# A change to a kernel

A Trainium2 kernel in raw Bass. Each change is traced through the code before it is run; then its result is given, and at the end why.

## The inputs

From the reference program:

~~~python
kernel_name = 'mk_macaron_d1_jaxref_r4_9c28f5'
_drawn_inputs = setup_inputs
def setup_inputs(seed: int=0):
    np.random.seed(seed)
    _w = jnp.asarray
    def _L0_attn_setup():
        import jax, jax.numpy as jnp
        import numpy as np
        E = 256
        HID = 256
        H = 16
        D = HID // H
        ROPE_BASE = 10000.0
        def _rope(t):
            S = t.shape[2]
            inv_freq = 1.0 / ROPE_BASE ** (jnp.arange(0, D, 2, dtype=jnp.float32) / D)
            ang = jnp.arange(S, dtype=jnp.float32)[:, None] * inv_freq[None, :]
            cos, sin = (jnp.cos(ang), jnp.sin(ang))
            t1, t2 = (t[..., 0::2], t[..., 1::2])
            r1 = t1 * cos - t2 * sin
            r2 = t1 * sin + t2 * cos
            return jnp.stack([r1, r2], axis=-1).reshape(t.shape).astype(t.dtype)
        key = jax.random.key(seed)
        ks = jax.random.split(key, 7)
        sc_in = 1.0 / np.sqrt(E)
        sc_hid = 1.0 / np.sqrt(HID)
        return {'x': jax.random.normal(ks[0], (2, 512, E), dtype=jnp.float32), 'Wq': jax.random.normal(ks[1], (HID, E), dtype=jnp.float32) * sc_in, 'Wk': jax.random.normal(ks[2], (HID, E), dtype=jnp.float32) * sc_in, 'Wv': jax.random.normal(ks[3], (HID, E), dtype=jnp.float32) * sc_in, 'bv': jax.random.normal(ks[4], (HID,), dtype=jnp.float32) * sc_in, 'Wo': jax.random.normal(ks[5], (E, HID), dtype=jnp.float32) * sc_hid, 'bo': jax.random.normal(ks[6], (E,), dtype=jnp.float32) * sc_hid}
    _L0_attn_in = _L0_attn_setup()
    def _L0_ffn_setup():
        import jax, jax.numpy as jnp
        import numpy as np
        import math
        BETA = 0.9
        THRESHOLD = 1.0
        NUM_STEPS = 5
        ALPHA = 2.0
        @jax.custom_vjp
        def spike_fn(u):
            return (u > 0).astype(u.dtype)
        def _spike_fwd(u):
            return (spike_fn(u), u)
        def _spike_bwd(u, g):
            s = jnp.pi / 2.0 * ALPHA * u
            return (g * (ALPHA / 2.0) / (1.0 + s * s),)
        spike_fn.defvjp(_spike_fwd, _spike_bwd)
        key = jax.random.key(seed)
        k1, k2, k3 = jax.random.split(key, 3)
        n_embd = 256
        x = jax.random.normal(k1, (4, 512, n_embd), dtype=jnp.float32)
        W_fc = jax.random.normal(k2, (4 * n_embd, n_embd), dtype=jnp.float32) / math.sqrt(n_embd)
        W_proj = jax.random.normal(k3, (n_embd, 4 * n_embd), dtype=jnp.float32) / math.sqrt(4 * n_embd)
        return {'x': x, 'W_fc': W_fc, 'W_proj': W_proj}
    _L0_ffn_in = _L0_ffn_setup()
    _d = {'L0_attn_x': _L0_attn_in['x'], 'L0_attn_Wq': _L0_attn_in['Wq'], 'L0_attn_Wk': _L0_attn_in['Wk'], 'L0_attn_Wv': _L0_attn_in['Wv'], 'L0_attn_bv': _L0_attn_in['bv'], 'L0_attn_Wo': _L0_attn_in['Wo'], 'L0_attn_bo': _L0_attn_in['bo'], 'L0_ffn_W_fc': _L0_ffn_in['W_fc'], 'L0_ffn_W_proj': _L0_ffn_in['W_proj']}
    _x0 = _d['L0_attn_x']
    _d['L0_attn_x'] = jax.random.normal(jax.random.fold_in(jax.random.key(seed), 1), (2, 2048, 256), dtype=_x0.dtype)
    del _x0
    return _d
def setup_inputs(seed=0):
    import zlib
    import numpy as np
    out = dict(_drawn_inputs(seed))
    spreads = {}
    factors = {}
    for name, (base, spread) in spreads.items():
        noise = np.random.default_rng([zlib.crc32(name.encode()), seed]).standard_normal(out[name].shape)
        drawn = base * np.exp(spread * noise) if base else spread * noise
        out[name] = jnp.asarray(drawn.astype(out[name].dtype))
    for name, factor in factors.items():
        out[name] = (out[name] * factor).astype(out[name].dtype)
    return out
~~~

## The kernel

This version passes the check below. Parts that the changes do not touch are left out, as marked.

~~~python
import concourse.bass as bass
from concourse import mybir
from contextlib import ExitStack
F32 = mybir.dt.float32
F32R = mybir.dt.float32r
BF16 = mybir.dt.bfloat16
ALU = mybir.AluOpType
ACT = mybir.ActivationFunctionType
AX = mybir.AxisListType
P = 128
E = 256
EC = E // P
F = 1024
FC = F // P
B = 2
S = 2048
TOK = B * S
CH = 512
T = CH // P
NC = TOK // CH
H = 16
D = 16
G = 4
NG = H // G
EPS = 1e-5
BETA = 0.9
THRESHOLD = 1.0
STEPS = 5
HB = 3
LAG = 2
QS, KS = (0, 0, 1, 1, 0, 2), (0, 1, 0, 1, 2, 0)
NT = len(QS)
KR = NT * D
KC = KR + 3
NEG = -3.0e38
def ffn_phase(nc, first, src, dst, w, io):
    tag = "a" if first else "c"
    with ExitStack() as ctx:
        def sb(name, shape, dt=F32):
            return ctx.enter_context(nc.sbuf_tensor(f"{name}_{tag}", shape, dt))
        def pb(name, shape, dt=F32):
            return ctx.enter_context(nc.psum_tensor(f"{name}_{tag}", shape, dt))
        def sem(name):
            return ctx.enter_context(nc.semaphore(f"{name}_{tag}"))
        PN = 3 * E if first else E
# ... lines 46 to 96 left out
        CONSTS = 16 * (4 if first else 2)
        SP = 3 * (STEPS - 1) + 1
        def rows(ap, c):
            return ap[bass.ds(c * CH, CH), :].rearrange("(t p) e -> p t e", p=P)
        def pipeline(eng, body):
            lo, hi, end = (3, NC - 1, NC + 2) if first else (2, NC - 1, NC + 1)
            def at(it, n):
                body(it, n + 1 < NC, n < NC, 1 <= n <= NC, first and n >= 2)
# ... lines 105 to 112 left out
        def _(sp):
            sp.dma_start(ident[:, :], w["ident"]).then_inc(s["const_in"], 16)
            sp.dma_start(bias[:, :], w["bv" if first else "bo"].partition_broadcast(P)).then_inc(s["const_in"], 16)
            if first:
                for tab, name in ((cosb, "cos"), (sinb, "sin")):
# ... lines 118 to 126 left out
            def body(it, pre, ffn, post, tail):
                if pre:
                    if first:
                        sp.wait_ge(s["pre_norm"], it + 1)
                    else:
                        sp.wait_ge(s["xb_done"], it + 1)
                        sp.wait_ge(s["a_T"], it + 1)
                        sp.dma_start(ain[:, :, :], rows(io["attn"], it + 1)).then_inc(s["a_in"], 16)
                    sp.dma_start(xin[:, :, :], rows(src, it + 1)).then_inc(s["x_in"], 16)
                if post:
                    m = it - 1
                    sp.wait_ge(s["sum_done"], m + 1)
                    sp.dma_start(rows(dst, m), xsum[:, :, :]).then_inc(s["sum_out"], 16)
                if first and ffn:
                    sp.dma_start(xres[:, :, :], rows(src, it)).then_inc(s["res_in"], 16)
                if tail:
                    j = it - 2
                    sp.wait_ge(s["fill_evac"], 6 * j + 6)
                    for a in range(3):
                        sp.dma_start(io["qkT"][a].rearrange("(k p) n -> p k n", p=P)[:, :, bass.ds(j * CH, CH)],
                                     qkT[:, a, :, :]).then_inc(s["qkT_out"], 16)
                if first and post:
                    sp.wait_ge(s["v_evac"], it)
                    sp.dma_start(rows(io["v"], it - 1), v[:, :, :]).then_inc(s["v_out"], 16)
# ... lines 151 to 169 left out
            def body(it, pre, ffn, post, tail):
                j = it - 2
                for f in range(FC):
                    if ffn:
                        n = it * FC + f
                        act.wait_ge(s["up_done"], n + 1)
                        if f >= 2 or post:
                            act.wait_ge(s["sq_done"], n - 1)
                        act.activation(relu[:, f % 2, :], ups[:, f % 2, :], ACT.Relu).then_inc(s["relu_done"], 1)
                        act.wait_ge(s["relu_done"], n + 1)
                        if f >= HB or post:
                            act.wait_ge(s["down_done"], n - HB + 1)
                        act.activation(h_hi[:, f % HB, :], relu[:, f % 2, :], ACT.Square).then_inc(s["hi_done"], 1)
                    if first and post and f == 3:
                        std("mid", it - 1, mln)
                    if first and pre and f == 4:
                        std("pre", it + 1, ln)
                    if tail and f == 4:
                        act.wait_ge(s["rope_done"], 2 * T * (j + 1))
                        act.wait_ge(s["fill_done"], 6 * j)
                        act.activation(parts[:, 0, :, :], rq[:, :, :], ACT.Copy).then_inc(s["p0_done"], 1)
                    if tail and f == 5:
                        act.wait_ge(s["rest_done"], j + 1)
                        act.activation(parts[:, 1, :, :], rest[:, :, :], ACT.Copy).then_inc(s["p1_done"], 1)
                    if first and post and f == 6:
                        act.wait_ge(s["qk_done"], T * (it - 1))
                        high("mid", it - 1, mT_hi)
                    if not first and pre and f == 3:
                        act.wait_ge(s["o_done"], it + 1)
                        act.wait_ge(s["a_T"], it + 2)
                        act.activation(mT_hi[:, :, :], tps[:, :, :], ACT.Copy).then_inc(s["a_hi"], 1)
                    if not first and pre and f == 6:
                        std("pre", it + 1, ln)
                if pre:
                    act.wait_ge(s["up_done"], FC * it + FC)
                    high("pre", it + 1, xT_hi)
                if tail:
                    parts_evac(j, 0)
                if ffn:
                    act.wait_ge(s["down_done"], FC * it + FC)
                    act.wait_ge(s["spike"], SP * it)
                    act.activation(y[:, :, :], yps[:, :, :], ACT.Copy).then_inc(s["y_evac"], 1)
                if tail:
                    for k in range(1, 6):
                        parts_evac(j, k)
                if first and post:
                    for t in range(T):
                        act.wait_ge(s["qk_done"], T * (it - 1) + t + 1)
                        if t == 0:
                            act.wait_ge(s["rope_done"], 2 * T * (it - 1))
                        act.activation(qk[:, t, :], gps[:, t % 2, :], ACT.Copy).then_inc(s["qk_evac"], 1)
# ... lines 221 to 232 left out
        def _(dve):
# ... lines 234 to 242 left out
            def norm(which, c, x, o, m, l):
# ... lines 244 to 255 left out
                for t in range(T):
                    last = dve.tensor_scalar(o[:, t, :], x[:, t, :], m[:, t, 0:1], l[:, 3, t:t + 1],
                                             ALU.subtract, ALU.mult)
                last.then_inc(s[which + "_norm"], 1)
            def low(which, c, hi, lo):
                dve.wait_ge(s[which + "_hi"], c + 1)
                dve.tensor_tensor(lo[:, :, :], tps[:, :, :], hi[:, :, :].bitcast(F32), ALU.subtract)\
                   .then_inc(s[which + "_evac"], 1)
            def spikes(c, k0, k1):
                for k in range(k0, k1):
# ... lines 266 to 278 left out
                    elif what == 1:
                        dve.scalar_tensor_tensor(out=mem[:, step % 2], in0=cur, scalar=sign * THRESHOLD,
                                                 in1=part[:, :, :], op0=above, op1=ALU.subtract)\
                           .then_inc(s["spike"], 1)
                    else:
                        dve.scalar_tensor_tensor(out=count[:, :, :], in0=mem[:, step % 2], scalar=-THRESHOLD,
                                                 in1=count[:, :, :], op0=ALU.is_lt, op1=ALU.add)\
                           .then_inc(s["spike"], 1)
            def sum_(c):
                dve.wait_ge(s["count_T"], c + 1)
                if first:
                    dve.wait_ge(s["res_in"], 16 * (c + 1))
                else:
                    dve.wait_ge(s["res_done"], c + 1)
                dve.wait_ge(s["sum_out"], 16 * c)
# ... lines 294 to 303 left out
            def body(it, pre, ffn, post, tail):
                j = it - 2
                for f in range(FC):
                    if ffn:
                        n = it * FC + f
                        dve.wait_ge(s["sq_done"], n + 1)
                        dve.wait_ge(s["hi_done"], n + 1)
                        if f >= HB or post:
                            dve.wait_ge(s["down_done"], n - HB + 1)
                        dve.tensor_tensor(h_lo[:, f % HB, :], hsq[:, f % 2, :], h_hi[:, f % HB, :].bitcast(F32),
                                          ALU.subtract).then_inc(s["lo_done"], 1)
                    if first:
                        if post and f == 2:
                            sum_(it - 1)
                            dve.wait_ge(s["sum_done"], it)
                            norm_stats("mid", it - 1, xsum, mstats, mmv, mln)
                        if post and f == 3:
                            norm("mid", it - 1, xsum, xm, mmv, mln)
                        if pre and f == 4:
                            dve.wait_ge(s["x_in"], 16 * (it + 2))
                            norm_stats("pre", it + 1, xin, stats, mv, ln)
                        if pre and f == 5:
                            norm("pre", it + 1, xin, xn, mv, ln)
                        if tail and f == 4:
                            dve.wait_ge(s["p0_done"], j + 1)
                            dve.tensor_tensor(rest[:, :, :], rq[:, :, :], parts[:, 0, :, :], ALU.subtract)\
                               .then_inc(s["rest_done"], 1)
                        if tail and f == 5:
                            dve.wait_ge(s["p1_done"], j + 1)
                            dve.tensor_tensor(parts[:, 2, :, :], rest[:, :, :], parts[:, 1, :, :], ALU.subtract)\
                               .then_inc(s["p2_done"], 1)
                        if post and f == 6:
                            low("mid", it - 1, mT_hi, mT_lo)
                    else:
                        if post and f < 5:
                            spikes(it - 1, 3 * f, min(3 * f + 3, SP))
                        if pre and f == 3:
                            low("a", it + 1, mT_hi, mT_lo)
                        if pre and f == 5:
                            attn_sum(it + 1)
                            norm_stats("pre", it + 1, x2, stats, mv, ln)
                        if pre and f == 6:
                            norm("pre", it + 1, x2, xn, mv, ln)
                        if post and f == 7:
                            sum_(it - 1)
                if pre:
                    low("pre", it + 1, xT_hi, xT_lo)
                if first and ffn:
                    spikes(it, 0, SP)
                if first and post:
                    dve.wait_ge(s["v_done"], it)
                    dve.wait_ge(s["v_out"], 16 * (it - 1))
                    dve.tensor_tensor(v[:, :, :], tps[:, :, :].rearrange("p c (t e) -> p (c t) e", e=E),
                                      bias[:, :].unsqueeze(1).broadcast_to([P, T, E]), ALU.add)\
                       .then_inc(s["v_evac"], 1)
            for i, (st, hi, lo) in enumerate(split):
                dve.wait_ge(s["w_hi"], i + 1)
                dve.tensor_tensor(lo, st, hi.bitcast(F32), ALU.subtract).then_inc(s["w_lo"], 1)
            if first:
                dve.wait_ge(s["x_in"], 16)
                norm_stats("pre", 0, xin, stats, mv, ln)
                norm("pre", 0, xin, xn, mv, ln)
            else:
                low("a", 0, mT_hi, mT_lo)
                attn_sum(0)
# ... lines 369 to 373 left out
        def _(pool):
            def rope(j, t):
# ... lines 376 to 378 left out
                def table(tab):
                    return tab[:, bass.ds(T * j + t, 1), :, :].rearrange("p o k i -> p (o k) i").unsqueeze(2)\
                        .broadcast_to([P, 2, H, D // 2])
                for n, (half, tab) in enumerate(((0, cosb), (1, sinb), (0, sinb), (1, cosb))):
                    pool.tensor_tensor(prod[:, n, :].rearrange("p (k h i) -> p k h i", k=2, h=H), x[:, :, :, :, half],
                                       table(tab), ALU.mult).then_inc(s["rope_mul"], 1)
# ... lines 385 to 407 left out
            def body(it, pre, ffn, post, tail):
                for f in range(FC):
                    if ffn:
                        n = it * FC + f
                        pool.wait_ge(s["relu_done"], n + 1)
                        if f >= 2 or post:
                            pool.wait_ge(s["lo_done"], n - 1)
                        pool.tensor_tensor(hsq[:, f % 2, :], relu[:, f % 2, :], relu[:, f % 2, :], ALU.mult)\
                            .then_inc(s["sq_done"], 1)
                    if tail and f < T:
                        rope(it - 2, f)
                    if not first and f == 0:
                        keep(it, ffn, post)
                    if not first and pre and f == 1:
                        add_bias(it + 1)
            pool.wait_ge(s["const_in"], CONSTS)
            if first:
                pool.wait_ge(s["w_lo"], 3)
            else:
                add_bias(0)
            pipeline(pool, body)
        @block.tensor
        def _(pe):
            def up(it, f, post):
                n = it * FC + f
                if f == 0:
                    pe.wait_ge(s["pre_evac"], it + 1)
                if f >= 2 or post:
                    pe.wait_ge(s["relu_done"], n - 1)
                for i, (wt, x, c) in enumerate([(a, b, c) for c in range(EC) for a, b in
                                                ((up_hi, xT_hi), (up_hi, xT_lo), (up_lo, xT_hi))]):
                    last = pe.matmul(ups[:, f % 2, :], wt[:, c, f * P:(f + 1) * P], x[:, c, :],
                                     start=(i == 0), stop=(i == 3 * EC - 1))
                last.then_inc(s["up_done"], 1)
            def down(it, f):
                if f == 0:
                    pe.wait_ge(s["y_evac"], it)
                pe.wait_ge(s["lo_done"], it * FC + f + 1)
                for c in range(EC):
                    for i, (wt, h) in enumerate(((down_hi, h_hi), (down_hi, h_lo), (down_lo, h_hi))):
                        last = pe.matmul(yps[:, c, :], wt[:, f, c * P:(c + 1) * P], h[:, f % HB, :],
                                         start=(f == 0 and i == 0), stop=(f == FC - 1 and i == 2))
                last.then_inc(s["down_done"], 1)
            def turn(x, done):
                for t in range(T):
                    for c in range(EC):
                        last = pe.transpose(tps[:, c, t * P:(t + 1) * P], x[:, t, c * P:(c + 1) * P], ident[:, :])
                last.then_inc(s[done], 1)
            def count_turn(c, pre):
                pe.wait_ge(s["spike"], SP * (c + 1))
# ... lines 458 to 462 left out
                for t in range(T):
                    for k in range(EC):
                        last = pe.transpose(gpsb[0][:, t * E + k * P:t * E + (k + 1) * P],
                                            count[:, k, t * P:(t + 1) * P], identb[:, :])
                last.then_inc(s["count_T"], 1)
            def fill(j, k, post=False):
                if k == 0:
# ... lines 470 to 474 left out
                for b in range(2):
                    blk = 2 * (k % 2) + b
                    for t in range(T):
                        last = pe.transpose(gpsb[k % 2][:, b * CH + t * P:b * CH + (t + 1) * P],
                                            parts[:, k // 2, t, blk * P:(blk + 1) * P], identb[:, :])
                last.then_inc(s["fill_done"], 1)
            def project(out, t, c0, c1):
                for i, (wt, x, c) in enumerate([(a, b, c) for c in range(EC) for a, b in
                                                ((proj_hi, mT_hi), (proj_hi, mT_lo), (proj_lo, mT_hi))]):
                    last = pe.matmul(out, x[:, c, t * P:(t + 1) * P], wt[:, c, c0:c1],
                                     start=(i == 0), stop=(i == 3 * EC - 1))
                return last
            def attn_turn(c):
                pe.wait_ge(s["a_in"], 16 * (c + 1))
                pe.wait_ge(s["pre_evac"], c)
                turn(ain, "a_T")
            def attn_out(c, post):
# ... lines 492 to 494 left out
                for t in range(T):
                    last = project(gps[:, t // 2, (t % 2) * E:(t % 2 + 1) * E], t, 0, E)
                last.then_inc(s["o_done"], 1)
            def body(it, pre, ffn, post, tail):
                j, m = it - 2, it - 1
                for f in range(FC):
                    if ffn:
                        up(it, f, post)
                    if first and post and f == 2:
                        count_turn(m, pre)
                    if first and post and f == 5:
                        pe.wait_ge(s["mid_norm"], it)
                        pe.wait_ge(s["v_evac"], m)
                        if ffn:
                            pe.wait_ge(s["pre_evac"], it + 1)
                        turn(xm, "mid_T")
                    if not first and pre and f == 2:
                        attn_turn(it + 1)
                    if not first and pre and f == 4:
                        attn_out(it + 1, post)
                    if not first and post and f == 6:
                        count_turn(m, pre)
                    if ffn and f >= LAG:
                        down(it, f - LAG)
                if pre:
                    pe.wait_ge(s["pre_norm"], it + 2)
                    if first:
                        pe.wait_ge(s["mid_evac"], it)
                    else:
                        pe.wait_ge(s["a_evac"], it + 2)
                    turn(xn, "pre_T")
                if ffn:
                    down(it, FC - 2)
                if tail:
                    fill(j, 0, post)
                if ffn:
                    down(it, FC - 1)
                if tail:
                    fill(j, 1)
                if first and post:
                    pe.wait_ge(s["mid_evac"], it)
                    if pre:
                        pe.wait_ge(s["pre_evac"], it + 2)
                    for t in range(T):
                        last = project(tps[:, t // 2, (t % 2) * E:(t % 2 + 1) * E], t, 2 * E, 3 * E)
                        if tail and t % 2 == 1:
                            fill(j, 2 + t // 2)
                    last.then_inc(s["v_done"], 1)
                    if tail:
                        fill(j, 4)
                        fill(j, 5)
                    for t in range(T):
                        if t < 2:
                            if tail:
                                pe.wait_ge(s["fill_evac"], 6 * j + 5 + t)
                        else:
                            pe.wait_ge(s["qk_evac"], T * m + t - 1)
                        if t == 0:
                            pe.wait_ge(s["sum_done"], it)
                        project(gps[:, t % 2, :], t, 0, 2 * E).then_inc(s["qk_done"], 1)
                elif tail:
                    for k in range(2, 6):
                        fill(j, k)
            pe.wait_ge(s["const_in"], CONSTS)
            pe.wait_ge(s["identb_ok"], 1)
            pe.wait_ge(s["w_lo"], 3)
            if not first:
                attn_turn(0)
                attn_out(0, False)
# ... lines 564 to 566 left out
def attention_phase(nc, w, io):
    with ExitStack() as ctx:
        def sb(name, shape, dt=F32):
            return ctx.enter_context(nc.sbuf_tensor(name, shape, dt))
        def pb(name, shape, dt=F32):
            return ctx.enter_context(nc.psum_tensor(name, shape, dt))
        def sem(name):
            return ctx.enter_context(nc.semaphore(name))
        KB = S // P
        NJ = S // CH
        PAIRS = B * NG // 2
        PBUF = 4
        VW = 32
        qT = [sb(f"qT{p}", [P, NJ, G, CH], BF16) for p in range(2)]
        kT = [sb(f"kT{p}", [P, G, S], BF16) for p in range(2)]
        v_in = [sb(f"v_in{p}", [P, KB, G * D]) for p in range(2)]
# ... lines 583 to 585 left out
        mask, maskb = sb("mask_b", [P, P]), sb("maskb", [P, P], BF16)
        maxes = sb("maxes", [P, G, T, NJ])
        negmax, negrest = sb("negmax", [P, G * T]), sb("negrest", [P, G * T])
        negparts = sb("negparts", [P, P // (G * T), G * T], BF16)
# ... lines 590 to 596 left out
        t_ps = pb("t_ps", [P, CH])
        const_in, const_ok, ones_ok = sem("const_in_b"), sem("const_ok_b"), sem("ones_ok")
        qk_in = [sem(f"qk_in{p}") for p in range(2)]
        vs_in = [sem(f"vs_in{p}") for p in range(2)]
        v_ready, s_done, exp_done, diag_done, pv_done = (sem(n) for n in (
            "v_ready", "s_done", "exp_done", "diag_done", "pv_done"))
        max_done, max_read, neg_done, neg_step, neg_turned, neg_out, shift_in = (sem(n) for n in (
            "max_done", "max_read", "neg_done", "neg_step", "neg_turned", "neg_out", "shift_in"))
        neg_zero = sem("neg_zero")
        passed = sem("passed_b")
        o_read, o_turned, denom_done, att_done, att_out = (sem(n) for n in (
            "o_read", "o_turned", "denom_done", "att_done", "att_out"))
        def step_no(n, j):
            return NJ * n + j
        def exp_units(n, j, i):
            return 80 * n + 4 * j * (j + 1) + 2 * i
        def key_blocks(n, j, i):
            return 40 * n + 2 * j * (j + 1) + i
        def max_units(n, j):
            return 160 * n + 8 * j * (j + 1)
        LOADS = 16 * NT * (NJ + 1)
        FREE_P, FREE_S, FREE_M = PBUF, 2, 2
        def following(dn, j):
            return (dn, j + 1) if j < NJ - 1 else (dn + 1, 0)
        def preceding(dn, j):
            return (dn, j - 1) if j else (dn - 1, NJ - 1)
        def exists(i, dn):
            return not isinstance(i, int) or 2 * i + dn < B * NG
        def steps(eng, body):
            turn = [(dn, j) for dn in range(2) for j in range(NJ)][2:] + [(2, 0), (2, 1)]
            body(0, 0, 0, False)
            body(0, 0, 1, False)
            with eng.Fori(0, PAIRS - 1) as i:
                for dn, j in turn:
                    body(i, dn, j, False)
            for dn, j in turn[:-2]:
                body(PAIRS - 1, dn, j, (dn, j) == (1, NJ - 1))
        def max_list(j):
            return [(t, h, k, CH if k < j else P * (t + 1)) for t in range(T) for h in range(G) for k in range(j + 1)]
        def max_share(j, jn, i):
            units, last = max_list(jn), T * j + T - 2
            a, b = (min(len(units), len(units) * x // last) for x in (i, i + 1))
            return list(range(a, b))
        def place(i, dn):
            i, dn = i + dn // 2, dn % 2
            return (i // 2) * S, ((i % 2) * 2 + dn) * (G * D)
        block = ctx.enter_context(nc.Block())
        @block.sync
        def _(sp):
            sp.dma_start(ident[:, :], w["ident"]).then_inc(const_in, 16)
            sp.dma_start(mask[:, :], w["mask"]).then_inc(const_in, 16)
            def load(i, dn, terms):
                tok, row = place(i, dn)
                p = dn % 2
                for m in terms:
                    q, k = (io["qkT"][a, bass.ds(row + first, G * D), bass.ds(tok, S)] for a, first in
                            ((QS[m], 0), (KS[m], E)))
                    for j in range(NJ):
                        sp.dma_start(qT[p][D * m:D * (m + 1), j, :, :],
                                     q[:, j * CH:(j + 1) * CH].rearrange("(h d) t -> d h t", d=D))\
                          .then_inc(qk_in[p], 16)
                    sp.dma_start(kT[p][D * m:D * (m + 1), :, :], k.rearrange("(h d) t -> d h t", d=D))\
                      .then_inc(qk_in[p], 16)
                    if m == 0:
                        sp.dma_start(v_in[p][:, :, :], io["v"][bass.ds(tok, S), bass.ds(row, G * D)]
                                     .rearrange("(k p) n -> p k n", p=P)).then_inc(vs_in[p], 16)
            def shift(i, dn, j):
                n = 2 * i + dn
                sp.wait_ge(neg_out, step_no(n, j) + 1)
                for a in range(3):
                    sp.dma_start(qT[dn % 2][KR + a:KR + a + 1, j, :, :],
                                 shiftT[a * G * T:(a + 1) * G * T, :]).then_inc(shift_in, 16)
            def body(i, dn, j, final):
                n = 2 * i + dn
                if not final:
                    shift(i, *following(dn, j))
                if j < 3 and exists(i, dn + 1):
                    if j == 0 and dn > 0:
                        sp.wait_ge(s_done, exp_units(n, 0, 0))
                        sp.wait_ge(v_ready, n)
                    load(i, dn + 1, (2 * j, 2 * j + 1))
                tok, row = place(i, dn)
                sp.wait_ge(att_done, step_no(n, j) + 1)
                sp.dma_start(io["attn"][bass.ds(tok + j * CH, CH), bass.ds(row, G * D)]
                             .rearrange("(t p) n -> p t n", p=P), att[:, :, :]).then_inc(att_out, 16)
            load(0, 0, range(NT))
            shift(0, 0, 0)
            steps(sp, body)
            sp.wait_ge(att_out, 16 * NJ * B * NG)
        @block.gpsimd
        def _(pool):
            for p in range(2):
                pool.memset(kT[p][KR:KC, :, :], 1.0).then_inc(ones_ok, 1)
                pool.wait_ge(ones_ok, 3 * p + 1)
                pool.memset(v_w[p][:, :, :, :], 0.0).then_inc(ones_ok, 1)
                pool.wait_ge(ones_ok, 3 * p + 2)
                pool.memset(v_w[p][:, :, :, D:D + 1], 1.0).then_inc(ones_ok, 1)
                pool.wait_ge(ones_ok, 3 * p + 3)
            def body(i, dn, j, final):
                n = 2 * i + dn
                for a in range(T):
                    pool.wait_ge(exp_done, FREE_S + exp_units(n, j, T * j + a + 1))
                    tile = probs[:, (T * j + a) % PBUF, :, P * a:P * (a + 1)]
                    pool.sem_inc(passed, 1)
                    pool.affine_select(out=tile, in_=tile, compare_op=ALU.is_ge, fill=0.0, base=0,
                                       pattern=[[0, G], [1, P]], channel_multiplier=-1).then_inc(diag_done, 1)
            steps(pool, body)
        @block.scalar
        def _(act):
# ... lines 706 to 714 left out
            def read_sum(i, dn, j):
                n = 2 * i + dn
                act.wait_ge(pv_done, FREE_P + key_blocks(n, j, T * j + T))
                act.wait_ge(o_turned, step_no(n, j))
                act.activation(osum[:, :], o_ps[:, :], ACT.Copy).then_inc(o_read, 1)
            def body(i, dn, j, final):
                n = 2 * i + dn
                for b in range(T * j + T):
                    off = max(0, b - T * j) * P
                    act.wait_ge(pv_done, key_blocks(n, j, b) + 1)
                    for hp in range(2):
                        act.wait_ge(s_done, exp_units(n, j, b) + hp + 1)
                        act.activation(probs[:, b % PBUF, 2 * hp:2 * hp + 2, off:CH], s_ps[hp][:, :, off:CH], ACT.Exp)\
                           .then_inc(exp_done, 1)
                    if b == 1 and (dn, j) != (0, 0):
                        read_sum(i, *preceding(dn, j))
                if j == 1 and exists(i, dn + 1):
                    widen(i, dn + 1)
                if final:
                    read_sum(i, dn, j)
            act.wait_ge(ones_ok, 6)
            widen(0, 0)
            steps(act, body)
        @block.vector
        def _(dve):
            dve.sem_inc(max_read, FREE_M)
            dve.memset(negparts[:, :, :], 0.0).then_inc(neg_zero, 1)
            dve.wait_ge(neg_zero, 1)
            def unit(i, dn, j, u):
                n = 2 * i + dn
                t, h, k, width = max_list(j)[u]
                dve.wait_ge(max_done, max_units(n, j) + u + 1)
                dve.tensor_reduce(maxes[:, h, t, k:k + 1], m_ps[:, u % 2, 0:width], AX.X, ALU.max)\
                   .then_inc(max_read, 1)
            def negate(i, dn, j):
                n = 2 * i + dn
                t = step_no(n, j)
                dve.wait_ge(max_read, FREE_M + max_units(n, j) + len(max_list(j)))
                dve.tensor_reduce(negmax[:, :], maxes[:, :, :, 0:j + 1].rearrange("p h t k -> p (h t) k"), AX.X,
                                  ALU.max, negate=True).then_inc(neg_step, 1)
                dve.wait_ge(neg_step, 4 * t + 1)
                dve.wait_ge(neg_turned, t)
                dve.tensor_copy(negparts[:, 0, :], negmax[:, :]).then_inc(neg_step, 1)
                dve.wait_ge(neg_step, 4 * t + 2)
                dve.tensor_tensor(negrest[:, :], negmax[:, :], negparts[:, 0, :], ALU.subtract).then_inc(neg_step, 1)
                dve.wait_ge(neg_step, 4 * t + 3)
                dve.tensor_copy(negparts[:, 1, :], negrest[:, :]).then_inc(neg_step, 1)
                dve.wait_ge(neg_step, 4 * t + 4)
                dve.tensor_tensor(negparts[:, 2, :], negrest[:, :], negparts[:, 1, :], ALU.subtract).then_inc(neg_done, 1)
                dve.wait_ge(neg_turned, t + 1)
                dve.wait_ge(shift_in, 48 * t)
                dve.tensor_copy(shiftT[:, :], t_ps[:, 0:P // 2].bitcast(BF16)[0:3 * G * T, :]).then_inc(neg_out, 1)
            def normalise(i, dn, j):
                n = 2 * i + dn
                t = step_no(n, j)
                dve.wait_ge(o_turned, t + 1)
                sums = t_ps[:, :].rearrange("p (g w) -> p g w", w=VW)
                dve.reciprocal(denom[:, :].unsqueeze(2), sums[:, :, D:D + 1]).then_inc(denom_done, 1)
                dve.wait_ge(denom_done, t + 1)
                dve.wait_ge(att_out, 16 * t)
                dve.tensor_tensor(att[:, :, :].rearrange("p t (h d) -> p (t h) d", d=D), sums[:, :, 0:D],
                                  denom[:, :].unsqueeze(2).broadcast_to([P, T * G, D]), ALU.mult)\
                   .then_inc(att_done, 1)
            def body(i, dn, j, final):
                for b in range(T * j + T):
                    if not final:
                        nx = following(dn, j)
                        for u in max_share(j, nx[1], b):
                            unit(i, *nx, u)
                    if b == 3 and (dn, j) != (0, 0):
                        normalise(i, *preceding(dn, j))
                if not final:
                    negate(i, *following(dn, j))
                else:
                    normalise(i, dn, j)
            for u in range(len(max_list(0))):
                unit(0, 0, 0, u)
            negate(0, 0, 0)
            steps(dve, body)
        @block.tensor
        def _(pe):
            pe.sem_inc(pv_done, FREE_P)
            def find(i, dn, j, u):
                n = 2 * i + dn
                t, h, k, width = max_list(j)[u]
                pe.wait_ge(max_read, max_units(n, j) + u + 1)
                q = qT[dn % 2][0:KR, j, h, t * P:(t + 1) * P]
                mm = pe.matmul(m_ps[:, u % 2, 0:width], q, kT[dn % 2][0:KR, h, k * CH:k * CH + width],
                               start=True, stop=(k < j))
                if k == j:
                    mm = pe.matmul(m_ps[:, u % 2, width - P:width], identb[:, :], maskb[:, :], start=False, stop=True)
                mm.then_inc(max_done, 1)
            def turn_max(i, dn, j):
                n = 2 * i + dn
                if (dn, j) != (0, 0):
                    pe.wait_ge(att_done, step_no(n, j) - 1)
                pe.wait_ge(neg_done, step_no(n, j) + 1)
                pe.transpose(t_ps[:, 0:P // 2].bitcast(BF16), negparts[:, :, :].rearrange("p a c -> p (a c)"),
                             identb[:, :]).then_inc(neg_turned, 1)
            def turn_sum(i, dn, j, final=False):
                n = 2 * i + dn
                if final:
                    pe.wait_ge(att_done, step_no(n, j))
                else:
                    pe.wait_ge(neg_out, step_no(n, j) + 2)
                pe.wait_ge(o_read, step_no(n, j) + 1)
                for t in range(T):
                    mm = pe.transpose(t_ps[:, t * P:(t + 1) * P], osum[:, t * P:(t + 1) * P], ident[:, :])
                mm.then_inc(o_turned, 1)
            def scores(i, dn, j, b):
                n = 2 * i + dn
                off = max(0, b - T * j) * P
                if b == 0:
                    pe.wait_ge(shift_in, 48 * (step_no(n, j) + 1))
                for hp in range(2):
                    pe.wait_ge(exp_done, exp_units(n, j, b) + hp + 1)
                    for h in range(2):
                        mm = pe.matmul(s_ps[hp][:, h, off:CH], kT[dn % 2][0:KC, 2 * hp + h, b * P:(b + 1) * P],
                                       qT[dn % 2][0:KC, j, 2 * hp + h, off:CH], start=True, stop=True)
                    mm.then_inc(s_done, 1)
            def products(i, dn, j, b):
                n = 2 * i + dn
                off = max(0, b - T * j) * P
                if b == 0:
                    pe.wait_ge(o_read, step_no(n, j))
                    if j == 0:
                        pe.wait_ge(v_ready, n + 1)
                if b < T * j:
                    pe.wait_ge(exp_done, FREE_S + exp_units(n, j, b + 1))
                else:
                    pe.wait_ge(diag_done, T * step_no(n, j) + b - T * j + 1)
                for h in range(G):
                    mm = pe.matmul(o_ps[VW * h:VW * (h + 1), off:CH], v_w[dn % 2][:, b, h, :],
                                   probs[:, b % PBUF, h, off:CH], start=(b == 0), stop=(b == T * j + T - 1))
                mm.then_inc(pv_done, 1)
            def body(i, dn, j, final):
                last = T * j + T
                for b in range(last):
                    scores(i, dn, j, b)
                    if not final:
                        nx = following(dn, j)
                        if b == 0 and nx[1] == 0:
                            n1 = nx[0]
                            pe.wait_ge(qk_in[n1 % 2], LOADS * (i + n1 // 2 + 1))
                        for u in max_share(j, nx[1], b):
                            find(i, *nx, u)
                    if b >= 2:
                        products(i, dn, j, b - 2)
                    elif (dn, j) != (0, 0):
                        pdn, pj = preceding(dn, j)
                        products(i, pdn, pj, T * pj + T - 2 + b)
                    if b == 3 and (dn, j) != (0, 0):
                        turn_sum(i, *preceding(dn, j))
                if not final:
                    turn_max(i, *following(dn, j))
                else:
                    for b in (last - 2, last - 1):
                        products(i, dn, j, b)
                    turn_sum(i, dn, j, True)
            pe.wait_ge(const_ok, 2)
            pe.wait_ge(ones_ok, 6)
            pe.wait_ge(qk_in[0], LOADS)
            for u in range(len(max_list(0))):
                find(0, 0, 0, u)
            turn_max(0, 0, 0)
            steps(pe, body)
def build(nc, x, w, out):
    x1 = nc.dram_tensor("x1", (TOK, E), F32, kind="Internal").ap()
    v = nc.dram_tensor("v_tok", (TOK, E), F32, kind="Internal").ap()
    qkT = nc.dram_tensor("qkT_parts", (3, 2 * E, TOK), BF16, kind="Internal").ap()
    attn = nc.dram_tensor("attn_tok", (TOK, E), F32, kind="Internal").ap()
    ffn_phase(nc, True, x, x1, w, {"v": v, "qkT": qkT})
    attention_phase(nc, w, {"v": v, "qkT": qkT, "attn": attn})
    ffn_phase(nc, False, x1, out, w, {"attn": attn})
def kernel(L0_attn_x, L0_attn_Wq, L0_attn_Wk, L0_attn_Wv, L0_attn_bv, L0_attn_Wo, L0_attn_bo, L0_ffn_W_fc,
           L0_ffn_W_proj):
    import numpy as np
    import concourse.bacc as bacc
    from concourse.bass_utils import run_bass_kernel_spmd
    f32 = np.float32
# ... lines 895 to 897 left out
    def table(t):
        return np.tile(np.concatenate([t * scale, t], axis=1).astype(f32), (B, 1))
# ... lines 900 to 914 left out
    w = {k: nc.dram_tensor(f"in_{k}", a.shape, F32, kind="ExternalInput").ap() for k, a in arrays.items()}
    out = nc.dram_tensor("out", (TOK, E), F32, kind="ExternalOutput").ap()
    build(nc, w["x"], w, out)
    r = run_bass_kernel_spmd(nc, [{f"in_{k}": a for k, a in arrays.items()}], core_ids=[0])
    return r.results[0]["out"].reshape(B, S, E)
~~~

## The check

Each version is built for the chip and then run in the instruction-level simulator with its race detector on. The run must end, and the outputs must be finite and agree with the reference within bounds. A version can fail by a data race, a semaphore race, a deadlock, NaN or inf, wrong values, a read of memory that it has not written, or a refusal by the build. The simulator fills memory that was never written with NaN and refuses most reads of bytes that still belong to an earlier tile.

## Change 1, to the kernel above

~~~diff
--- before.py
+++ after.py
@@ -612,12 +612,46 @@
             return 80 * n + 4 * j * (j + 1) + 2 * i
         def key_blocks(n, j, i):
             return 40 * n + 2 * j * (j + 1) + i
-        def max_units(n, j):
-            return 160 * n + 8 * j * (j + 1)
+        SLOTS = NJ * (NJ + 1) * T // 2
+        UNITS = [(j, t, h, k, CH if k < j else P * (t + 1))
+                 for j in range(NJ) for t in range(T) for h in range(G) for k in range(j + 1)]
+        MAX_FROM, MAX_TO = -18, 21
+        def place_units():
+            cost = [u[4] + 110 for u in UNITS]
+            room = []
+            for s in range(MAX_FROM, MAX_TO):
+                j, b = [(j, b) for j in range(NJ) for b in range(T * j + T)][s % SLOTS]
+                room.append(1 + T - max(0, b - T * j))
+            slots, done, full, u = {}, 0, 0, 0
+            for s, r in zip(range(MAX_FROM, MAX_TO), room):
+                full += r * sum(cost) / sum(room)
+                slots[s] = []
+                while u < len(UNITS) and (done + cost[u] / 2 <= full):
+                    slots[s].append(u)
+                    done += cost[u]
+                    u += 1
+            assert u == len(UNITS)
+            return slots
+        unit_slots = place_units()
+        found = [max(s for s in unit_slots for u in unit_slots[s] if UNITS[u][0] == m) for m in range(NJ)]
+        TURN, OUT = 1, 2
+        turn_slots = {f + TURN: m for m, f in enumerate(found)}
+        out_slots = {f + OUT: m for m, f in enumerate(found)}
+        found_slots = {f: m for m, f in enumerate(found)}
+        SUM = 3
+        sum_slots = [2 * j * (j + 1) + SUM for j in range(NJ)]
+        def due(slots, s):
+            return [(ahead, slots[x]) for ahead, x in ((0, s), (1, s - SLOTS)) if x in slots]
+        def turns_before_sum(j):
+            return sum(x <= sum_slots[j] for x in turn_slots) + sum(SLOTS + x <= sum_slots[j] for x in turn_slots)
+        def sums_before_turn(m):
+            x = found[m] + TURN
+            return sum(y < x for y in sum_slots) - sum(y >= x + SLOTS for y in sum_slots) - 1
         LOADS = 16 * NT * (NJ + 1)
         FREE_P, FREE_S, FREE_M = PBUF, 2, 2
-        def following(dn, j):
-            return (dn, j + 1) if j < NJ - 1 else (dn + 1, 0)
+        def wait(eng, sem, value):
+            if not isinstance(value, int) or value > 0:
+                eng.wait_ge(sem, value)
         def preceding(dn, j):
             return (dn, j - 1) if j else (dn - 1, NJ - 1)
         def exists(i, dn):
@@ -631,12 +665,6 @@
                     body(i, dn, j, False)
             for dn, j in turn[:-2]:
                 body(PAIRS - 1, dn, j, (dn, j) == (1, NJ - 1))
-        def max_list(j):
-            return [(t, h, k, CH if k < j else P * (t + 1)) for t in range(T) for h in range(G) for k in range(j + 1)]
-        def max_share(j, jn, i):
-            units, last = max_list(jn), T * j + T - 2
-            a, b = (min(len(units), len(units) * x // last) for x in (i, i + 1))
-            return list(range(a, b))
         def place(i, dn):
             i, dn = i + dn // 2, dn % 2
             return (i // 2) * S, ((i % 2) * 2 + dn) * (G * D)
@@ -668,19 +696,28 @@
                                  shiftT[a * G * T:(a + 1) * G * T, :]).then_inc(shift_in, 16)
             def body(i, dn, j, final):
                 n = 2 * i + dn
-                if not final:
-                    shift(i, *following(dn, j))
                 if j < 3 and exists(i, dn + 1):
-                    if j == 0 and dn > 0:
+                    if j == 0 and (dn > 0):
                         sp.wait_ge(s_done, exp_units(n, 0, 0))
                         sp.wait_ge(v_ready, n)
                     load(i, dn + 1, (2 * j, 2 * j + 1))
+                for b in range(T * j + T):
+                    if b == SUM and (dn, j) != (0, 0):
+                        store(i, *preceding(dn, j))
+                    for ahead, m in due(out_slots, key_blocks(0, j, b)):
+                        if exists(i, dn + ahead):
+                            shift(i, dn + ahead, m)
+                if final:
+                    store(i, dn, j)
+            def store(i, dn, j):
                 tok, row = place(i, dn)
-                sp.wait_ge(att_done, step_no(n, j) + 1)
+                sp.wait_ge(att_done, step_no(2 * i + dn, j) + 1)
                 sp.dma_start(io["attn"][bass.ds(tok + j * CH, CH), bass.ds(row, G * D)]
                              .rearrange("(t p) n -> p t n", p=P), att[:, :, :]).then_inc(att_out, 16)
             load(0, 0, range(NT))
-            shift(0, 0, 0)
+            for x in range(MAX_FROM, 0):
+                if x in out_slots:
+                    shift(0, 0, out_slots[x])
             steps(sp, body)
             sp.wait_ge(att_out, 16 * NJ * B * NG)
         @block.gpsimd
@@ -740,20 +777,20 @@
             dve.sem_inc(max_read, FREE_M)
             dve.memset(negparts[:, :, :], 0.0).then_inc(neg_zero, 1)
             dve.wait_ge(neg_zero, 1)
-            def unit(i, dn, j, u):
-                n = 2 * i + dn
-                t, h, k, width = max_list(j)[u]
-                dve.wait_ge(max_done, max_units(n, j) + u + 1)
+            def unit(i, dn, u):
+                n = 2 * i + dn
+                j, t, h, k, width = UNITS[u]
+                dve.wait_ge(max_done, len(UNITS) * n + u + 1)
                 dve.tensor_reduce(maxes[:, h, t, k:k + 1], m_ps[:, u % 2, 0:width], AX.X, ALU.max)\
                    .then_inc(max_read, 1)
             def negate(i, dn, j):
                 n = 2 * i + dn
                 t = step_no(n, j)
-                dve.wait_ge(max_read, FREE_M + max_units(n, j) + len(max_list(j)))
+                dve.wait_ge(max_read, FREE_M + len(UNITS) * n + 8 * (j + 1) * (j + 2))
                 dve.tensor_reduce(negmax[:, :], maxes[:, :, :, 0:j + 1].rearrange("p h t k -> p (h t) k"), AX.X,
                                   ALU.max, negate=True).then_inc(neg_step, 1)
                 dve.wait_ge(neg_step, 4 * t + 1)
-                dve.wait_ge(neg_turned, t)
+                wait(dve, neg_turned, t)
                 dve.tensor_copy(negparts[:, 0, :], negmax[:, :]).then_inc(neg_step, 1)
                 dve.wait_ge(neg_step, 4 * t + 2)
                 dve.tensor_tensor(negrest[:, :], negmax[:, :], negparts[:, 0, :], ALU.subtract).then_inc(neg_step, 1)
@@ -761,8 +798,10 @@
                 dve.tensor_copy(negparts[:, 1, :], negrest[:, :]).then_inc(neg_step, 1)
                 dve.wait_ge(neg_step, 4 * t + 4)
                 dve.tensor_tensor(negparts[:, 2, :], negrest[:, :], negparts[:, 1, :], ALU.subtract).then_inc(neg_done, 1)
+            def send(i, dn, j):
+                t = step_no(2 * i + dn, j)
                 dve.wait_ge(neg_turned, t + 1)
-                dve.wait_ge(shift_in, 48 * t)
+                wait(dve, shift_in, 48 * t)
                 dve.tensor_copy(shiftT[:, :], t_ps[:, 0:P // 2].bitcast(BF16)[0:3 * G * T, :]).then_inc(neg_out, 1)
             def normalise(i, dn, j):
                 n = 2 * i + dn
@@ -775,29 +814,35 @@
                 dve.tensor_tensor(att[:, :, :].rearrange("p t (h d) -> p (t h) d", d=D), sums[:, :, 0:D],
                                   denom[:, :].unsqueeze(2).broadcast_to([P, T * G, D]), ALU.mult)\
                    .then_inc(att_done, 1)
+            def slot(i, dn, x, ahead):
+                for u in unit_slots.get(x, []):
+                    unit(i, dn + ahead, u)
+                if x in found_slots:
+                    negate(i, dn + ahead, found_slots[x])
+                if x in out_slots:
+                    send(i, dn + ahead, out_slots[x])
             def body(i, dn, j, final):
                 for b in range(T * j + T):
-                    if not final:
-                        nx = following(dn, j)
-                        for u in max_share(j, nx[1], b):
-                            unit(i, *nx, u)
-                    if b == 3 and (dn, j) != (0, 0):
+                    x = key_blocks(0, j, b)
+                    slot(i, dn, x, 0)
+                    if exists(i, dn + 1):
+                        slot(i, dn, x - SLOTS, 1)
+                    if b == SUM and (dn, j) != (0, 0):
                         normalise(i, *preceding(dn, j))
-                if not final:
-                    negate(i, *following(dn, j))
-                else:
+                if final:
                     normalise(i, dn, j)
-            for u in range(len(max_list(0))):
-                unit(0, 0, 0, u)
-            negate(0, 0, 0)
+            for x in range(MAX_FROM, 0):
+                slot(0, 0, x, 0)
             steps(dve, body)
         @block.tensor
         def _(pe):
             pe.sem_inc(pv_done, FREE_P)
-            def find(i, dn, j, u):
-                n = 2 * i + dn
-                t, h, k, width = max_list(j)[u]
-                pe.wait_ge(max_read, max_units(n, j) + u + 1)
+            def find(i, dn, u):
+                n = 2 * i + dn
+                j, t, h, k, width = UNITS[u]
+                if u == 0:
+                    pe.wait_ge(qk_in[dn % 2], LOADS * (i + dn // 2 + 1))
+                pe.wait_ge(max_read, len(UNITS) * n + u + 1)
                 q = qT[dn % 2][0:KR, j, h, t * P:(t + 1) * P]
                 mm = pe.matmul(m_ps[:, u % 2, 0:width], q, kT[dn % 2][0:KR, h, k * CH:k * CH + width],
                                start=True, stop=(k < j))
@@ -806,17 +851,16 @@
                 mm.then_inc(max_done, 1)
             def turn_max(i, dn, j):
                 n = 2 * i + dn
-                if (dn, j) != (0, 0):
-                    pe.wait_ge(att_done, step_no(n, j) - 1)
+                wait(pe, att_done, NJ * n + sums_before_turn(j))
+                wait(pe, neg_out, step_no(n, j))
                 pe.wait_ge(neg_done, step_no(n, j) + 1)
                 pe.transpose(t_ps[:, 0:P // 2].bitcast(BF16), negparts[:, :, :].rearrange("p a c -> p (a c)"),
                              identb[:, :]).then_inc(neg_turned, 1)
             def turn_sum(i, dn, j, final=False):
                 n = 2 * i + dn
-                if final:
-                    pe.wait_ge(att_done, step_no(n, j))
-                else:
-                    pe.wait_ge(neg_out, step_no(n, j) + 2)
+                wait(pe, att_done, step_no(n, j))
+                if not final:
+                    pe.wait_ge(neg_out, NJ * (n + (j + 1) // NJ) + turns_before_sum((j + 1) % NJ))
                 pe.wait_ge(o_read, step_no(n, j) + 1)
                 for t in range(T):
                     mm = pe.transpose(t_ps[:, t * P:(t + 1) * P], osum[:, t * P:(t + 1) * P], ident[:, :])
@@ -850,33 +894,31 @@
             def body(i, dn, j, final):
                 last = T * j + T
                 for b in range(last):
+                    x = key_blocks(0, j, b)
                     scores(i, dn, j, b)
-                    if not final:
-                        nx = following(dn, j)
-                        if b == 0 and nx[1] == 0:
-                            n1 = nx[0]
-                            pe.wait_ge(qk_in[n1 % 2], LOADS * (i + n1 // 2 + 1))
-                        for u in max_share(j, nx[1], b):
-                            find(i, *nx, u)
+                    slot(i, dn, x, 0)
+                    if exists(i, dn + 1):
+                        slot(i, dn, x - SLOTS, 1)
                     if b >= 2:
                         products(i, dn, j, b - 2)
                     elif (dn, j) != (0, 0):
                         pdn, pj = preceding(dn, j)
                         products(i, pdn, pj, T * pj + T - 2 + b)
-                    if b == 3 and (dn, j) != (0, 0):
+                    if b == SUM and (dn, j) != (0, 0):
                         turn_sum(i, *preceding(dn, j))
-                if not final:
-                    turn_max(i, *following(dn, j))
-                else:
+                if final:
                     for b in (last - 2, last - 1):
                         products(i, dn, j, b)
                     turn_sum(i, dn, j, True)
+            def slot(i, dn, x, ahead):
+                for u in unit_slots.get(x, []):
+                    find(i, dn + ahead, u)
+                if x in turn_slots:
+                    turn_max(i, dn + ahead, turn_slots[x])
             pe.wait_ge(const_ok, 2)
             pe.wait_ge(ones_ok, 6)
-            pe.wait_ge(qk_in[0], LOADS)
-            for u in range(len(max_list(0))):
-                find(0, 0, 0, u)
-            turn_max(0, 0, 0)
+            for x in range(MAX_FROM, 0):
+                slot(0, 0, x, 0)
             steps(pe, body)
 def build(nc, x, w, out):
     x1 = nc.dram_tensor("x1", (TOK, E), F32, kind="Internal").ap()
~~~

### Trace

1. The hunks, in order.
   - `max_units` goes. `UNITS`, `place_units`, `found`, `turn_slots`, `out_slots`, `sum_slots`, `due` and two count helpers come in; they set where score maxima are found.
   - `following` goes. `wait` drops waits on integers of 0 or less.
   - `max_list` and `max_share` go.
   - SP: `shift` (qT rows KR.., `shift_in`) moves to out slots, and the attention store (`att`, `att_out`) moves to b == SUM.
   - DVE: `unit` (`maxes`, `m_ps`, `max_read`) uses the flat numbering. `negate` loses its last copy to `send` (`shiftT`, `t_ps`, `neg_out`).
   - PE: `find` takes over the `qk_in` wait; `turn_max` and `turn_sum` get new counts on `att_done` and `neg_out`.

2. The placement. SLOTS = 4·5·4/2 = 40. UNITS holds 16, 32, 48 and 64 units for j = 0..3, 160 in all. The diagonal units of one j cost 4·(238+366+494+622) = 6880, and each of the 16·j others costs 622. Cumulative costs are 6880, 23712, 50496 and 87232.
   Room: s = -18 is 22 mod 40, which is (j=2, b=10), room 3; s = -17 has 2; s = -16..-4 has 5 each; -3, -2, -1 have 4, 3, 2. Cumulative room is 79 after -1, 93 after slot 3, 113 after 7, 127 after 11, 167 after 19 and 172 after 20. One room is 87232/172 = 507.16.

3. The `found` slots. A last unit costs 622 and is placed once cumulative cost less 311 fits.
   - j=0: 6569 needs 12.95 rooms; -16 reaches 10 and -15 reaches 15, so found[0] = -15.
   - j=1: 46.14 rooms; -9 reaches 45, -8 reaches 50: -8.
   - j=2: 98.95 rooms; slot 4 reaches 98, slot 5 reaches 103: 5.
   - j=3: 171.39 rooms: 20.

   Turns fall at -14, -7, 6, 21, outs at -13, -6, 7, 22, and sums at 3, 7, 15, 27. Outs 7 and 22 precede the starts of j=2 (12) and j=3 (24), and all units are placed, so the assert holds.

4. Are `m_ps` halves reused safely? `find` waits `max_read >= 160n+u+1`. With the seed of 2 that means u-1 reads have finished, so unit u-2 has been read. 160 is even, so parity carries over between heads. Head n ends at slot 20 and head n+1 starts at 22, so the numbering stays monotone on PE and DVE.

5. Does the slot that ends one j also hold units of the next? The loop `while u < len(UNITS) and (done + cost[u] / 2 <= full)` does not look at j. At slot -15, full = 15·507.16 = 7607 and done = 6880 after j=0. The next unit is u=16, (j=1, t=0, h=0, k=0), cost 622: 6880+311 = 7191 fits, so it goes into slot -15. The following one, cost 238, needs 7502+119 = 7621 and does not fit. So slot -15 ends with unit 16.

6. What does DVE do in slot -15? `slot` runs every `unit` first and only then `negate(i, dn + ahead, found_slots[x])`. Unit 16 writes `maxes[:, h, t, k:k + 1]`, that is `maxes[:, 0, 0, 0:1]`, and increments `max_read` to 19. `negate` for j=0 waits `FREE_M + len(UNITS) * n + 8 * (j + 1) * (j + 2)` = 2+0+16 = 18, then reads `maxes[:, :, :, 0:1]`, which includes the column unit 16 writes.
   The value 18 is reached by unit 15. No wait stands between unit 16's write and that read. The Trainium skill's VectorE page says that the DRAIN does not make a same-engine read-after-write safe, and measured stale reads of a reduce's result by the next operation. This kernel elsewhere puts a wait on each step of the chain, `dve.wait_ge(neg_step, 4 * t + 1)` and its followers, and even after the memset of `negparts`. The removed code issued exactly one j's units before `negate`, so its count covered all of them.

7. Is it a single accident? Slot -8: full = 25358, done = 23712; j=2 units k=0, 1, 2 of (t0, h0) fit, and `negate` of j=1 reads columns 0:2. Slot 5: full = 52238, done = 50496; j=3 units k=0, 1, 2 fit (52051 <= 52238), and `negate` of j=2 reads 0:3 directly after the k=2 write. The pattern recurs for every head.

8. Would the values alone betray it? Row block (t0, h0) of j=0 gets the maximum of another query block. The shift enters one softmax row's numerator and `reciprocal` denominator alike, so it cancels while exp stays in range. With normally drawn inputs of moderate scores, wrong values are not the expected symptom; the unordered access is.

9. `turn_max` counts on `att_done`. m=0: 0-1-1 = -2, and at slot 26 of the previous head 4n-2 sums are done. m=1: -1; m=2: 4n; m=3: 4n+2. All match sums at 3, 7, 15, 27, and negative integers of the first head are skipped by `wait`.

10. `turn_sum` counts on `neg_out`. Slot 3: 2 turns, outs -13 and -6 done. Slot 7: 3, and DVE runs `send` before `normalise` in that slot. Slot 15: 3. Slot 27: 4 own turns plus 40-14 = 26 <= 27, giving 5. On ordinary heads the next head's out at 27 supplies the fifth, again before `normalise`.

11. And the last head? There n = 7, i = 3, dn = 1. At j=3, b=3 the call is `turn_sum(i, *preceding(dn, j))` with `final` False, so PE waits `neg_out >= 4·7+5 = 33`. `exists(3, 2)` is 8 < 8, false, so DVE and SP skip the next head. `send` is the only writer of `neg_out` and runs 4·8 = 32 times. PE would stand there for ever. This is a second fault, certain on every schedule but met only in the last head.

12. SP at slot 7: `store` waits `att_done`, which needs DVE's `send(2)`; that waits `shift_in` for m=1, issued at slot -6. The later shift of m=2 is not needed by this store, so no cycle forms there.

13. Weighing. Two faults stand on printed lines. The unordered write and read of `maxes` is met first, in the prologue at slot -15 of head 0, and is present on every schedule. The unreachable `neg_out` of 33 comes only at slot 27 of head 7. The forecast is that the race detector stops the run on `maxes`; if it let one engine's order stand, the run would end in the hang.

Verdict before the run: it fails with a data race (chance of passing: 2 in 100).

### Result

The version failed with a data race.

~~~text
RaceCondition: Single-core race (core 0)
READ(maxes) without proper synchronization with prior op WRITE(maxes) which is DVE instruction #525, but this READ is only synchronized with DVE instructions through #524.
Prior Instruction I-5382 : DVE TensorReduce wait:S[max_done]>=17 out=[dt.float32@maxes_set:[[64, 128], [1, 1]]] in=[dt.float32@m_ps_set:[[1024, 128], [1, 512]]] op=AluOpType.max axis=AxisListType.X  update:S[max_read]++1
Current Instruction I-5384 : DVE TensorReduce wait:S[max_read]>=18 out=[dt.float32@negmax_set:[[16, 128], [1, 16]]] in=[dt.float32@maxes_set:[[64, 128], [4, 16], [1, 1]]] op=AluOpType.max axis=AxisListType.X negate=True  update:S[neg_step]++1
~~~

## Trying a fix

Step 6 found it: `I-5382` is unit 16's write of `maxes` (`max_done` 17), and `I-5384`, waiting `max_read` 18, covers only unit 15. `place_units` must end slots where j changes, preserving each maximum. Step 11's unreachable `neg_out` 33 is also mended: absent heads must not be counted.

~~~diff
--- before.py
+++ after.py
@@ -627,5 +627,6 @@
                 full += r * sum(cost) / sum(room)
                 slots[s] = []
-                while u < len(UNITS) and (done + cost[u] / 2 <= full):
+                while u < len(UNITS) and (done + cost[u] / 2 <= full) and \
+                        (not slots[s] or UNITS[slots[s][0]][0] == UNITS[u][0]):
                     slots[s].append(u)
                     done += cost[u]
@@ -643,6 +644,7 @@
         def due(slots, s):
             return [(ahead, slots[x]) for ahead, x in ((0, s), (1, s - SLOTS)) if x in slots]
-        def turns_before_sum(j):
-            return sum(x <= sum_slots[j] for x in turn_slots) + sum(SLOTS + x <= sum_slots[j] for x in turn_slots)
+        def turns_before_sum(j, more):
+            return sum(x <= sum_slots[j] for x in turn_slots) + \
+                (sum(SLOTS + x <= sum_slots[j] for x in turn_slots) if more else 0)
         def sums_before_turn(m):
             x = found[m] + TURN
@@ -861,5 +863,6 @@
                 wait(pe, att_done, step_no(n, j))
                 if not final:
-                    pe.wait_ge(neg_out, NJ * (n + (j + 1) // NJ) + turns_before_sum((j + 1) % NJ))
+                    pe.wait_ge(neg_out, NJ * (n + (j + 1) // NJ) +
+                               turns_before_sum((j + 1) % NJ, exists(i, dn + (j + 1) // NJ + 1)))
                 pe.wait_ge(o_read, step_no(n, j) + 1)
                 for t in range(T):
~~~

Unit 16 moves to slot -14, so `negate` at -15 waits for exactly the 16 units whose maxima it reads; the other boundaries move alike. The `found` slots stay at -15, -8, 5 and 20, and the assert still holds. The last head waits for `neg_out` 32, which DVE supplies. The remaining risk is an order in the new interleaving of `t_ps` or the loads that the first race hid; the counts recomputed for them agree. Chance of passing: 88 in 100.

The patched version passed the check.

The pass confirms that the two edits together clear the check; the run tested neither alone, so the `neg_out` mend rests on its count, and the version was not run on a chip. The new condition in `place_units` cures the race: every `negate` reads only its own j's maxima. It gives up starting the next j's units in the slot that ends a j; those units move to the following slot. The printed code shows no further place to mend.

## Why change 1 failed

A read must be synchronised with the last prior write of its bytes, same engine included: the race detector applies that rule, and the kernel's own `neg_step` waits keep it. Before the change, one j's units stood alone before each `negate`, so its count covered every earlier write. For the second fault the rule is that a wait may count only increments that will be made.

The Trainium skill's VectorE page says that the DRAIN does not make a same-engine read-after-write safe, and measured stale reads of a `tensor_reduce` result taken as the next operation's per-partition scalar operand, and of the tail of a tile read by the next `tensor_copy`. So the missing order is real on trn2, though a `tensor_reduce` result read as the next operation's tensor input is not itself one of the cases measured there. A larger count in the wait would not have been enough: it would order the read, but unit 16 would still have replaced the j=0 maximum by one of j=1. Harm to the output is unclear: a wrong shift cancels in the softmax while exp stays in range (not run).

The trace in hindsight. The forecast was right. Steps 5 and 6 decided it, and the message confirms their unit and their count. Recounted, 7191 fits under 7607 and 7621 does not, and the last units of the four j still fall in slots -15, -8, 5 and 20. Step 11's hang was not reached by the failing run; its arithmetic, 33 awaited against 32 sends, holds in the failing code. The patched version leaves the absent next head out of the count. Step 8, that values would hide the first fault, stays not run.

To carry over. When work items are packed into time slots by cost, check whether a slot can hold the end of one group and the start of the next, and whether the next group writes bytes that a consumer placed at the slot's end has still to read. That consumer must come before those writes, or they must go elsewhere, and its wait must cover every earlier write of the bytes it reads. For waits that count ahead into the next head, recount the last head, where there is no next one.
